# A change to a kernel

A Trainium2 kernel in raw Bass. Each change is traced through the code before it is run; then its result is given, and at the end why.

## The inputs

From the reference program:

~~~python
kernel_name = 'mk_gnn_resnorm_d4_gnn_r16_7f1e6d'
~~~

The reference program's inputs, by name, type and shape:

~~~text
x: float32 [3125, 256]
src: int32 [103125]
dst: int32 [103125]
edge_type_32: int32 [103125]
edge_weight: float32 [103125]
edge_weight1: float32 [103125, 1]
node_vec: float32 [3125]
L0_gnn_Wq: float32 [256, 256]
L0_gnn_bq: float32 [256]
L0_gnn_Wk: float32 [256, 256]
L0_gnn_bk: float32 [256]
L0_gnn_Wv: float32 [256, 256]
L0_gnn_bv: float32 [256]
L0_gnn_Wskip: float32 [256, 256]
L0_gnn_bskip: float32 [256]
L0_gnn_gamma: float32 [256]
L0_gnn_beta: float32 [256]
L1_gnn_bases: float32 [8, 256, 256]
L1_gnn_w_comp: float32 [32, 8]
L2_gnn_fc1_w: float32 [256, 256]
L2_gnn_attn_l1: float32 [8, 32]
L2_gnn_attn_r1: float32 [8, 32]
L2_gnn_bias1: float32 [256]
L2_gnn_fc2_w: float32 [256, 256]
L2_gnn_attn_l2: float32 [1, 256]
L2_gnn_attn_r2: float32 [1, 256]
L2_gnn_bias2: float32 [256]
L2_gnn_wb0: float32 [256, 256]
L2_gnn_bb0: float32 [256]
L2_gnn_wb1: float32 [256, 512]
L2_gnn_bb1: float32 [256]
L3_gnn_gat_w: float32 [256, 256]
L3_gnn_gat_a_src: float32 [4, 64]
L3_gnn_gat_a_tgt: float32 [4, 64]
L3_gnn_gat_b: float32 [256]
L3_gnn_ln_local_g: float32 [256]
L3_gnn_ln_local_b: float32 [256]
L3_gnn_ln_global_g: float32 [256]
L3_gnn_ln_global_b: float32 [256]
L3_gnn_ln2_g: float32 [256]
L3_gnn_ln2_b: float32 [256]
L3_gnn_in_proj_w: float32 [512, 256]
L3_gnn_conv_w: float32 [256, 4]
L3_gnn_conv_b: float32 [256]
L3_gnn_x_proj_w: float32 [48, 256]
L3_gnn_dt_proj_w: float32 [256, 16]
L3_gnn_dt_proj_b: float32 [256]
L3_gnn_A_log: float32 [256, 16]
L3_gnn_D_param: float32 [256]
L3_gnn_out_proj_w: float32 [256, 256]
L3_gnn_wl: float32 [256, 256]
L3_gnn_wg: float32 [256, 256]
L3_gnn_ff1_w: float32 [512, 256]
L3_gnn_ff1_b: float32 [512]
L3_gnn_ff2_w: float32 [256, 512]
L3_gnn_ff2_b: float32 [256]
~~~

## The kernel

This version passes the check below. Parts that the changes do not touch are left out, as marked.

~~~python
from contextlib import ExitStack
import concourse.bass as bass
from concourse import mybir
F32 = mybir.dt.float32
I32 = mybir.dt.int32
BF16 = mybir.dt.bfloat16
ALU = mybir.AluOpType
ACT = mybir.ActivationFunctionType
X = mybir.AxisListType.X
P = 128
N = 3125
E = 103125
F = 256
T = (N + P - 1) // P
NP = T * P
RELS = 32
BASES = 8
EP = 125
EC = E // EP
HIST_HI, HIST_LO = 50, 64
HB = 32
EC_PAD = 832
S = 8
# ... lines 24 to 27 left out
WORDS = 5
META = WORDS * S
# ... lines 30 to 35 stand in the diff
    def __init__(self, eng, sem, base=0):
        self.eng, self.sem, self.base, self.n = eng, sem, base, 0
    def add(self, ins):
        ins.then_inc(self.sem, 1)
        self.n += 1
    def wait(self):
        self.eng.wait_ge(self.sem, self.base + self.n)
    def do(self, ins):
        self.add(ins)
        self.wait()
def new_steps(eng, sem):
    eng.sem_clear(sem)
    return Steps(eng, sem)
# ... lines 49 to 54 left out
def on_all(vec, n=P):
    return rows_of(vec).to_broadcast([n, vec.shape[0]])
def prime(pool, dr, spare, sem):
    pool.dma_start(spare[:], dr["info"][0:1, :]).then_inc(sem, 16)
def tile_loop(nc, eng, first, end):
    return nc.Fori(first, end, engines=(eng.engine,), head_slot={eng.engine: 0})
# ... lines 61 to 63 left out
def count_edges(nc, io, dr, runs, runs_stored):
    with ExitStack() as ctx:
        def sb(name, shape, dt=F32):
            return ctx.enter_context(nc.sbuf_tensor(name, shape, dt))
        names = ["e_pads", "e_loaded", "e_iota", "e_steps", "e_casts", "e_hot0", "e_hot1", "e_summed0", "e_summed1",
                 "e_zeroed", "e_hist", "e_counts", "e_packed", "e_runs", "e_stored"]
        sems = {n[2:]: nc.alloc_semaphore(n) for n in names}
# ... lines 71 to 81 left out
        iota = sb("e_io", [EP, HIST_LO], BF16)
# ... lines 83 to 95 left out
                sp.dma_start(tile[:, 0:EC], rows).then_inc(sems["loaded"], 16)
                sp.dma_start(tile[0:EP - 1, EC:W], rows[1:EP, 0:RUN]).then_inc(sems["loaded"], 16)
# ... lines 98 to 109 left out
            nc.gpsimd.iota(iota_i[:], [[1, HIST_LO]], base=0, channel_multiplier=0).then_inc(sems["iota"], 1)
        @block.vector
        def _(v):
            st = Steps(v, sems["steps"])
# ... lines 114 to 116 left out
            v.wait_ge(sems["iota"], 1)
            st.do(nc.vector.tensor_copy(iota[:], iota_i[:]))
            v.wait_ge(sems["loaded"], 16 * 7)
# ... lines 120 to 142 left out
            act.wait_ge(sems["loaded"], 16 * 7)
# ... lines 144 to 160 left out
            pe.wait_ge(sems["steps"], 1)
# ... lines 162 to 175 left out
def order_nodes(nc, io, dr, runs_stored):
    with ExitStack() as ctx:
        def sb(name, shape, dt=F32):
            return ctx.enter_context(nc.sbuf_tensor(name, shape, dt))
        names = ["n_pad", "n_degrees", "n_loaded", "n_iota", "n_steps", "n_starts", "n_stored", "n_reloaded", "n_keys",
                 "n_keys_stored", "n_info", "n_scattered", "n_limits", "n_signs", "n_placed"]
        sems = {n[2:]: nc.alloc_semaphore(n) for n in names}
        deg_all = sb("n_degall", [P, NP])
        junk = sb("n_junk", [P, NP], BF16)
# ... lines 185 to 187 left out
        deg, start, key, nv = (sb("n_" + k, [P, T]) for k in ("deg", "start", "key", "nv"))
# ... lines 189 to 192 left out
        info = sb("n_infosb", [P, T, 4], I32)
        cnt = sb("n_cnt", [P, 4])
        lane_i, col_i = sb("n_lanei", [P, 1], I32), sb("n_coli", [P, P], I32)
        lane, col, tri = sb("n_lane", [P, 1]), sb("n_col", [P, P]), sb("n_tri", [P, P])
# ... lines 197 to 216 left out
                sp.wait_ge(sems["keys"], 1)
                sp.dma_start(dr["keys"].rearrange(by_col, p=P), key[:]).then_inc(sems["keys_stored"], 16)
# ... lines 219 to 223 left out
        def _(pool):
            nc.gpsimd.memset(nv[:], 1.0e30).then_inc(sems["pad"], 1)
            nc.gpsimd.iota(lane_i[:], [[0, 1]], base=0, channel_multiplier=1).then_inc(sems["iota"], 1)
            nc.gpsimd.iota(col_i[:], [[1, P]], base=0, channel_multiplier=0).then_inc(sems["iota"], 1)
            nc.gpsimd.iota(node_i[:], [[P, T]], base=0, channel_multiplier=1).then_inc(sems["iota"], 1)
            pool.wait_ge(sems["info"], 4)
            for t in range(T):
                pool.wait_ge(sems["placed"], t + 1)
                pool.indirect_dma_start(out=dr["info"], in_=info[:, t, :], in_offset=None,
                                        out_offset=bass.IndirectOffsetOnAxis(ap=place[:, t:t + 1], axis=0)
# ... lines 234 to 236 left out
        def _(v):
            st = Steps(v, sems["steps"])
            v.wait_ge(sems["iota"], 3)
# ... lines 240 to 247 left out
            v.wait_ge(sems["loaded"], 16 * 4)
            st.do(v.tensor_tensor_scan(cum[:], row[:], zero[:], 0.0, ALU.add, ALU.add))
            v.tensor_tensor(cum[:], cum[:], row[:], ALU.subtract).then_inc(sems["starts"], 1)
            v.tensor_tensor(key[:], key[:], nv[:], ALU.add).then_inc(sems["keys"], 1)
            def others(t):
                own = deg[:, t:t + 1]
                lo, hi = t * P, (t + 1) * P
                if t:
                    st.add(v.tensor_scalar(junk[:, 0:lo], deg_all[:, 0:lo], own, 0.0, ALU.is_ge, ALU.add,
                                           accum_out=cnt[:, 0:1]))
                else:
                    st.add(v.memset(cnt[:, 0:1], 0.0))
                if t < T - 1:
                    st.add(v.tensor_scalar(junk[:, hi:NP], deg_all[:, hi:NP], own, 0.0, ALU.is_gt, ALU.add,
                                           accum_out=cnt[:, 1:2]))
                else:
                    st.add(v.memset(cnt[:, 1:2], 0.0))
            def own_tile(t):
                own = deg[:, t:t + 1]
                block_of = deg_all[:, t * P:(t + 1) * P]
                st.do(v.tensor_scalar(junk[:, 0:P], block_of, own, 0.0, ALU.is_gt, ALU.add, accum_out=cnt[:, 2:3]))
                st.do(v.scalar_tensor_tensor(junk[:, 0:P], block_of, own, tri[:], ALU.is_equal, ALU.mult,
                                             accum_out=cnt[:, 3:4]))
            def rank(t):
                own_tile(t)
                if by_act(t):
                    v.wait_ge(sems["signs"], acts(t + 1))
                    st.do(v.scalar_tensor_tensor(cnt[:, 0:1], signs[:, t, 0:1], float(NP - P), signs[:, t, 1:2],
# ... lines 276 to 278 left out
                else:
                    others(t)
                    st.wait()
                    st.do(v.tensor_reduce(total[:], cnt[:, 0:4], X, ALU.add))
# ... lines 283 to 286 left out
            v.tensor_copy(info[:, :, 0], node_i[:]).then_inc(sems["info"], 1)
# ... lines 288 to 295 stand in the diff
        def _(act):
            act.wait_ge(sems["degrees"], 32)
            act.wait_ge(sems["limits"], 2)
            for t in range(T):
                if by_act(t):
# ... lines 301 to 303 left out
                    for k, (lo, hi, limit) in enumerate(((0, t * P, at_least), ((t + 1) * P, NP, above))):
                        if lo < hi:
                            act.activation(sign[turn % 2][:, lo:hi], deg_all[:, lo:hi], ACT.Sign, bias=limit[:, t:t + 1],
                                           accum_out=signs[:, t, k:k + 1]).then_inc(sems["signs"], 1)
    finish(nc, list(sems.values()))
def fetch_nodes(nc, io, dr, kp, pr):
    with ExitStack() as ctx:
        def sb(name, shape, dt=F32):
            return ctx.enter_context(nc.sbuf_tensor(name, shape, dt))
        names = ["f_loaded", "f_steps", "f_zero", "f_pad", "f_iota"]
        sems = {n[2:]: nc.alloc_semaphore(n) for n in names}
        first = sb("f_first", [1, T], I32)
        tile_i, tile_no = sb("f_tilei", [1, T], I32), sb("f_tileno", [1, T])
        per_i = sb("f_per", [1, 3, T], I32)
        per = sb("f_perf", [1, 3, T])
# ... lines 319 to 326 left out
        def _(sp):
            with nc.allow_non_contiguous_dma(reason="records of four words"):
                sp.dma_start(kp["info"][:], dr["info"].rearrange("(t p) w -> p t w", p=P)).then_inc(sems["loaded"], 16)
                sp.dma_start(first[:], dr["info"].rearrange("(t p) w -> p w t", p=P)[0:1, 2, :]
                             ).then_inc(sems["loaded"], 16)
            sp.wait_ge(sems["loaded"], 32)
        @block.gpsimd
        def _(pool):
            nc.gpsimd.iota(i1[:], [[1, P]], base=0, channel_multiplier=0).then_inc(sems["iota"], 1)
            nc.gpsimd.iota(i2[:], [[0, 1]], base=0, channel_multiplier=1).then_inc(sems["iota"], 1)
            nc.gpsimd.iota(i3[:], [[1, S]], base=0, channel_multiplier=0).then_inc(sems["iota"], 1)
            nc.gpsimd.iota(tile_i[:], [[1, T]], base=1, channel_multiplier=0).then_inc(sems["iota"], 1)
# ... lines 339 to 352 left out
            st = Steps(v, sems["steps"])
# ... lines 354 to 357 left out
            v.wait_ge(sems["iota"], 4)
# ... lines 359 to 364 left out
            v.wait_ge(sems["loaded"], 32)
# ... lines 366 to 406 left out
def build_slots(nc, io, dr, kp, pr):
    with ExitStack() as ctx:
        def sb(name, shape, dt=F32):
            return ctx.enter_context(nc.sbuf_tensor(name, shape, dt))
# ... lines 411 to 413 left out
        sems = {n[2:]: nc.alloc_semaphore(n) for n in names}
        x_in = [nc.alloc_semaphore(f"b_x{t}") for t in range(T)]
# ... lines 416 to 426 left out
        xt = [[sb(f"p_xt{k}{j}", [P, 2, P]) for j in range(2)] for k in range(2)]
# ... lines 428 to 432 left out
        PER = 11
# ... lines 434 to 443 left out
            st = Steps(v, sems["steps"])
# ... lines 445 to 448 left out
                v.tensor_scalar(starts[k][:], kp["info"][:, :, 1], float(k * RUN), None, ALU.add
                                ).then_inc(sems["tables"], 1)
            st.add(v.tensor_scalar(edge[:], kp["info"][:, :, 1], float(W), None, ALU.add))
# ... lines 452 to 481 left out
                v.wait_ge(sems["made"], 2 * t + 1)
# ... lines 483 to 485 left out
                v.wait_ge(sems["made"], 2 * t + 2)
# ... lines 487 to 584 left out
                        pe.wait_ge(sems["xt"], 2 * (t - 2) + k + 1)
# ... lines 586 to 591 left out
                    pe.wait_ge(sems["xt"], 2 * t + k + 1)
# ... lines 593 to 609 left out
                        act.wait_ge(sems["made"], 2 * (t - 2) + k + 1)
                    act.wait_ge(sems["turned"], 2 * t + k + 1)
                    act.activation(xt[k][j][:], ps_t[k][j], ACT.Copy).then_inc(sems["xt"], 1)
# ... lines 613 to 620 left out
    finish(nc, [*sems.values(), *x_in, pr["loaded"]])
# ... lines 622 to 639 left out
    v.tensor_scalar(small[:, 8:9], small[:, 7:8], EPS, None, ALU.add).then_inc(sems["variance"], 1)
def normal_apply(v, st, sems, small, out, src, n, gain=None, offset=None):
    v.wait_ge(sems["root"], n)
# ... lines 643 to 650 left out
    act.wait_ge(sems["variance"], n)
    act.activation(small[:, 9:10], small[:, 8:9], ACT.Sqrt).then_inc(sems["root"], 1)
# ... lines 653 to 685 left out
        self.before, self.pairs = code >> TAIL_BITS, count >> 1
# ... lines 687 to 703 left out
        self.pairs, self.tail = later >> 1, later & 1
# ... lines 705 to 727 left out
def visit(eng, kp, t, chunk, in_first=None):
# ... lines 729 to 749 left out
        def sb(name, shape, dt=F32):
            return ctx.enter_context(nc.sbuf_tensor(f"{layer}_{name}", shape, dt))
        def sem(name):
            s = nc.alloc_semaphore(f"{layer}_{name}")
            all_sems.append(s)
            return s
# ... lines 756 to 758 left out
        begun, folded = sem("begun"), sem("folded")
        pace, steps, logits_ready, probs_ready = sem("pace"), sem("steps"), sem("logits_ready"), sem("probs_ready")
        loaded, rows_ready, written, xt_ready = sem("loaded"), sem("rows_ready"), sem("written"), sem("xt_ready")
        turned, made, pre_gelu, gelu_done = sem("turned"), sem("made"), sem("pre_gelu"), sem("gelu_done")
        new_x, ended, summed, added = sem("new_x"), sem("ended"), sem("summed"), sem("added")
        probs_in = sem("probs_in")
        sems = {"stats": sem("stats"), "variance": sem("variance"), "root": sem("root")}
# ... lines 766 to 779 left out
            own = sb("own", [P, 8])
        logit, logit2 = sb("logit", [P, S + 1, h]), sb("logit2", [P, S, h])
        prob = ps_prob[:, 0:(S + 1) * h].rearrange("p (s h) -> p s h", h=h)
        top, new_top, den, part = (sb(n, [P, h]) for n in ("top", "newtop", "den", "part"))
# ... lines 784 to 791 left out
        xt, ht = sb("xt", [P, 2, P]), sb("ht", [P, 2, P])
        stage = sb("stage", [P, F + HN])
        node = sb("node", [P, 2], I32)
# ... lines 795 to 956 left out
                st.add(v.tensor_copy(node[:, 0:1], kp["info"][:, bass.ds(t, 1), 0]))
# ... lines 958 to 978 left out
            def tile(t, first):
                w = Visit(v, kp, t)
                st = new_steps(v, steps)
                st.add(v.memset(top[:], LOW))
                st.add(v.tensor_copy(own[:] if layer == "conv" else own[:, 0:H],
                                     tile_of(kp["a"], t) if layer == "conv" else
                                     kp["er"][:, bass.ds(t, 1), 0:H].rearrange("p a h -> p (a h)")))
                st.wait()
                v.sem_inc(begun, 1)
                logits(st, w, 0, 0)
                if not first:
                    n = st.n
                    end_tile(st, t - 1, w.chunks)
                    v.sem_inc(ended, 1)
                    assert st.n - n == END, (layer, 2, st.n - n)
                if not pe_sums:
                    st.do(v.memset(den[:], 0.0))
                weigh(st, w, 0, 0)
                if not first:
                    finish_tile(st, t - 1, 0)
                logits(st, w, 0, 1)
                if not first:
                    finish_tile(st, t - 1, 1)
                weigh(st, w, 0, 1)
                if not first:
                    finish_tile(st, t - 1, 2)
                done = PRO if first else TILE
                assert st.n == done + 2 * PER, (layer, 3, st.n, done, PER)
                def chunk(w, a, b):
                    st = new_steps(v, steps)
                    logits(st, w, a, b)
                    weigh(st, w, a, b)
                    assert st.n == PER, (layer, 0, st.n)
                    v.sem_inc(ended, 1)
                v.sem_inc(ended, 1)
                with v.If(w.pairs > 1):
                    with v.Fori(1, w.pairs) as a:
                        chunk(w, a, 0)
                        chunk(w, a, 1)
                with v.If(w.tail > 0):
                    chunk(w, w.pairs, TAIL_BUF)
# ... lines 1020 to 1133 left out
def count_pairs(nc, dr, kp):
    G, HALF = P // D8, P // D8 // 2
    with ExitStack() as ctx:
        def sb(name, shape, dt=F32):
            return ctx.enter_context(nc.sbuf_tensor("c_" + name, shape, dt))
        names = ["iota", "made_iota", "record_in", "turned", "taken", "steps", "hot0", "hot1", "summed0", "summed1",
                 "counted", "freed", "stored0", "stored1", "pace"]
        sems = {n: nc.alloc_semaphore("c_" + n) for n in names}
# ... lines 1142 to 1145 left out
        number, base = sb("number", [P, STRETCH], BF16), sb("base", [P, 1])
        part_i = sb("parti", [P, G], I32)
        rest, key = sb("rest", [P, G, 2], BF16), sb("key", [P, G, 2], BF16)
# ... lines 1149 to 1170 left out
                sp.wait_ge(sems["turned"], r)
# ... lines 1172 to 1174 left out
            nc.gpsimd.iota(number_i[:], [[1, STRETCH]], base=0, channel_multiplier=0).then_inc(sems["iota"], 1)
            nc.gpsimd.iota(lane_i[:], [[0, 1]], base=0, channel_multiplier=1).then_inc(sems["iota"], 1)
        @block.vector
        def _(v):
            st = Steps(v, sems["steps"])
            st.add(v.memset(zero[:], 0.0))
            st.add(v.memset(tiny[:], TINY))
            v.wait_ge(sems["iota"], 2)
# ... lines 1183 to 1187 left out
                st = new_steps(v, sems["steps"])
                v.wait_ge(sems["turned"], r + 1)
# ... lines 1190 to 1219 left out
                             ).then_inc(sems["turned"], 1)
# ... lines 1221 to 1251 left out
        def _(act):
            act.sem_inc(sems["freed"], COUNT_BANKS)
            act.wait_ge(sems["made_iota"], 1)
            def store(t):
                act.wait_ge(sems["freed"], COUNT_BANKS * (t + 2))
                act.dma_start(dr["pairs"][t].rearrange("(g d) (m r) -> (d m) g r", d=D8, r=STRETCH),
# ... lines 1258 to 1271 left out
def dense_layer(nc, io, dr, kp):
# ... lines 1273 to 1280 left out
    with ExitStack() as ctx:
        def sb(name, shape, dt=F32):
# ... lines 1283 to 1289 stand in the diff
        vec = {n: sb("v_" + n, [P, w]) for n, w in (("L2_gnn_bias2", F), ("L3_gnn_gat_a_src", F),
# ... lines 1291 to 1294 left out
        el_row, el_low = sb("elrow", [P, NP]), sb("ellow", [P, NP])
        er_part = sb("erpart", [P, T])
        diag = [sb(f"diag{k}", [P, P]) for k in range(2)]
        pairs = [sb(f"pairs{k}", [P, NP]) for k in range(2)]
        logit = [sb(f"logit{k}", [P, NP]) for k in range(2)]
        room = kp["b"][:].rearrange("p t f -> p (t f)")
        weight = [room[:, k * NP:(k + 1) * NP] for k in range(2)]
        flipped = sb("flipped", [P, NP])
        top, lift = ([sb(f"{n}{k}", [P, 1]) for k in range(2)] for n in ("top", "lift"))
        minus_half = sb("minushalf", [P, 1])
        part, tmp = sb("part", [P, 1]), sb("tmp", [P, F])
# ... lines 1306 to 1309 left out
        xt = sb("xt", [P, 2, P])
# ... lines 1311 to 1318 left out
        def _(sp):
            sp.dma_start(table[:], dr["gat2"].rearrange("(h p) w -> p h w", p=P)).then_inc(sems["table_in"], 16)
            for n in vec:
                flat = io[n] if len(io[n].shape) == 1 else io[n].rearrange("a b -> (a b)")
                sp.dma_start(vec[n][:, 0:F], on_all(flat)).then_inc(sems["loaded"], 16)
            sp.dma_start(w_gat[:, :, 0:F], halves(io["gat"])).then_inc(sems["loaded"], 16)
            for t in range(T):
                if t > 1:
                    sp.wait_ge(sems["masked"], t - 1)
                sp.dma_start(pairs[t % 2][:], dr["pairs"][t]).then_inc(pairs_in[t % 2], 16)
        @block.gpsimd
        def _(pool):
            def scatter(t):
                k = t % 3
                pool.wait_ge(sems["rows_ready"], t + 1)
                pool.indirect_dma_start(out=dr["gat3"], in_=stage[k][:], in_offset=None,
                                        out_offset=bass.IndirectOffsetOnAxis(ap=kp["info"][:, t, 0:1], axis=0)
                                        ).then_inc(written[k], 16)
# ... lines 1337 to 1342 stand in the diff
            def base(t):
# ... lines 1344 to 1346 left out
                nc.gpsimd.tensor_tensor(a, a, vec["L2_gnn_bias2"][:], ALU.add).then_inc(sems["based"], 1)
            def root(t):
                pool.wait_ge(sems["variance"], t + 1)
                st.do(nc.gpsimd.tensor_scalar(small[t % 2][:, 9:10], small[t % 2][:, 7:8], EPS, None, ALU.add))
                nc.gpsimd.tensor_tensor(small[t % 2][:, 8:9], small[t % 2][:, 9:10], minus_half[:], ALU.pow
                                        ).then_inc(sems["root"], 1)
# ... lines 1353 to 1358 stand in the diff
                if t + 2 < T:
                    base(t + 2)
# ... lines 1361 to 1364 left out
        def _(v):
            st = Steps(v, sems["steps"])
# ... lines 1367 to 1376 left out
            v.wait_ge(sems["loaded"], 16 * LOADS)
            for k in range(2):
                for i, name in enumerate(("L3_gnn_gat_a_src", "L3_gnn_gat_a_tgt")):
                    st.do(v.tensor_tensor(tmp[:], w_gat[:, k, 0:F], vec[name][:, 0:F], ALU.mult))
                    st.do(v.tensor_reduce(w_gat[:, k, F + i * HN:F + (i + 1) * HN],
                                          tmp[:].rearrange("p (h d) -> p h d", h=HN), X, ALU.add))
            v.sem_inc(sems["folded"], 1)
            v.wait_ge(sems["el_kept"], 2 * GROUPS)
            def mask(t):
                z, x = logit[t % 2], pairs[t % 2]
# ... lines 1387 to 1401 left out
                v.wait_ge(sems["based"], t + 1)
# ... lines 1403 to 1406 left out
                v.sem_inc(sems["variance"], 1)
            def new_rows(t):
                k = t % 2
                if t > 2:
                    v.wait_ge(sems["rows_ready"], t - 2)
                    v.wait_ge(written[t % 3], 32 * (t // 3))
                v.wait_ge(sems["root"], t + 1)
                st.do(v.tensor_scalar(cur[t % 3][:], out[k][:], small[k][:, 6:7], small[k][:, 8:9], ALU.subtract, ALU.mult))
                v.sem_inc(sems["new_x"], 1)
# ... lines 1416 to 1425 left out
        def _(act):
            def keep_el(g):
                first, end = part_of(g)
# ... lines 1429 to 1441 left out
            def keep_group(t, g):
                first, end = part_of(g)
# ... lines 1444 to 1450 left out
                act.wait_ge(sems["turned"], t + 1)
                act.activation(xt[:], ps_t, ACT.Copy).then_inc(sems["xt"], 1)
# ... lines 1453 to 1476 left out
        def _(pe):
# ... lines 1478 to 1486 left out
            def flip(n):
                t, g = n // GROUPS, n % GROUPS
                first, end = part_of(g)
# ... lines 1490 to 1497 left out
            def sum_group(n):
                t, g = n // GROUPS, n % GROUPS
                first, end = part_of(g)
# ... lines 1501 to 1503 left out
                for h in range(first, end):
# ... lines 1505 to 1507 left out
            def turn_rows(t):
                pe.wait_ge(sems["new_x"], t + 1)
                transposed(pe, ps_t, cur[t % 3], ident).then_inc(sems["turned"], 1)
            def project(t):
                pe.wait_ge(sems["xt"], t + 1)
                if t:
                    pe.wait_ge(sems["rows_ready"], t)
                product(pe, ps_row, xt, w_gat).then_inc(sems["made"], 1)
# ... lines 1516 to 1531 left out
    return normal_apply(v, st, sems, small, out, src, sems["roots_before"] + sems["roots_asked"], gain, offset)
# ... lines 1533 to 1538 stand in the diff
        def sem(name):
            s = nc.alloc_semaphore("rel_" + name)
            all_sems.append(s)
            return s
        all_sems = []
        indexed, gathered, spread, released = (
            [sem(f"{n}{b}") for b in range(3)] for n in ("indexed", "gathered", "spread", "released"))
        loaded, iota_made, zeroed, cleared = sem("loaded"), sem("iota"), sem("zeroed"), sem("cleared")
        record_in, record_taken = sem("record_in"), sem("record_taken")
        record_turned, decoded = sem("record_turned"), sem("decoded")
        hot_turned, hot_in, weights_made, weighed = sem("hot_turned"), sem("hot_in"), sem("weights_made"), sem("weighed")
# ... lines 1550 to 1555 stand in the diff
        record, words = sb("record", [C, J, 3 * S]), sb("words", [C, 3, P])
        coming, norm = sb("coming", [P, C], I32), sb("norm", [P, C])
# ... lines 1558 to 1564 left out
        spares = [sb(f"spare{b}", [1, 4], I32) for b in range(4)]
        small, out, cur, tmp = sb("small", [P, 12]), sb("out", [P, F]), sb("cur", [P, F]), sb("tmp", [P, F])
# ... lines 1567 to 1575 stand in the diff
        ps_hot = bank[5][:].rearrange("p (i c) -> p i c", i=4)
        ps_made, weight = bank[6][:, 0:C * BASES], bank[6][:, C * BASES:2 * C * BASES]
        ps_end = bank[7]
# ... lines 1579 to 1592 stand in the diff
                             io["L1_gnn_w_comp"]).then_inc(loaded, 16)
            def load_record(r):
                sp.dma_start(record[:], dr["slots"][bass.ds(r * 2, 2) if not isinstance(r, int) else slice(0, 2)
                                                    ].rearrange("k (g d) w -> (k g) d w", d=J)[:, :, 2 * S:5 * S]
                             ).then_inc(record_in, 16)
# ... lines 1598 to 1613 stand in the diff
            limit = pool.to_reg(NP - 1)
            def gather(w, a, b):
# ... lines 1616 to 1619 left out
                for g in range(S):
                    pool.indirect_dma_start(
                        out=rows[b][:, g, :], out_offset=None, in_=dr["x1"],
                        in_offset=bass.IndirectOffsetOnAxis(ap=index[b][:, g:g + 1], axis=0),
                        bounds_check=limit, oob_is_err=False).then_inc(gathered[b], 16)
            def scatter(t):
                pool.wait_ge(rows_ready, t + 2)
                pool.sem_inc(pace, 1)
                pool.indirect_dma_start(out=dr["gat1"], in_=stage[:], in_offset=None,
                                        out_offset=bass.IndirectOffsetOnAxis(ap=node[:, 0:1], axis=0)
# ... lines 1630 to 1644 left out
        def _(v):
            st = Steps(v, steps)
# ... lines 1647 to 1657 stand in the diff
                v.wait_ge(record_turned, r + 2)
                v.wait_ge(hot_turned, r + 1)
# ... lines 1660 to 1665 left out
                v.tensor_tensor(hot[:], over_dims(ps_record[:, 2, :], RELS), over_slots(kind_no[:], C), ALU.is_equal
# ... lines 1667 to 1683 left out
            def node_sums(st, t):
                v.wait_ge(summed, t + 1)
# ... lines 1686 to 1728 stand in the diff
                decode(w.records + a + 1)
                hand_index(0, 0, w.uses(a, 0))
# ... lines 1731 to 1739 stand in the diff
                with v.If(w.tail > 0):
                    tail(w)
# ... lines 1742 to 1746 left out
            for k in range(2):
                for i, name in enumerate((left, right)):
                    st.do(v.tensor_tensor(tmp[:], fc1[:, k, 0:F], name[:], ALU.mult))
# ... lines 1750 to 1767 stand in the diff
            def take_record(r):
# ... lines 1769 to 1785 left out
            def finish_tile(t):
                root_of(act, sems, small, t + 1)
                act.wait_ge(turned, t + 1)
                act.activation(xt[:], ps_t, ACT.Copy).then_inc(xt_ready, 1)
                act.activation(tile_of(kp["x"], t), cur[:], ACT.Copy)
                act.wait_ge(made, t + 1)
                act.wait_ge(written, 16 + 16 * t)
                act.activation(stage[:], ps_end[:, 0:F + HN], ACT.Copy)
                act.activation(kp["er"][:, bass.ds(t, 1), 0:HN].rearrange("p a h -> p (a h)"),
                               ps_end[:, F + HN:wide], ACT.Copy).then_inc(rows_ready, 1)
            def tile(t, before):
                w = Visit(act, kp, t)
                take_record(w.records + 1)
                if before is not None:
                    take_sums(before, w.before, w.tails)
                take_hot(w.records + 1)
                if before is not None:
                    finish_tile(before)
                with act.If(w.pairs > 1):
                    with act.Fori(1, w.pairs) as a:
                        take_record(w.records + a + 1)
                        take_hot(w.records + a + 1)
                with act.If(w.tail > 0):
                    take_record(w.records + w.pairs + 1)
                    take_hot(w.records + w.pairs + 1)
# ... lines 1811 to 1819 left out
        def _(pe):
# ... lines 1821 to 1872 left out
            def pair(w, a, t=None, before=None):
                r = w.records + a
                turn_record(r + 1)
                if before is not None:
                    apply_bases(before, 0)
                add_chunk(w, a, 0, t)
                if before is not None:
                    apply_bases(before, 1)
                turn_hot(r + 1)
                pe.wait_ge(spread[1], w.uses(a, 1) + 1)
                make_weights(r + 1)
                add_chunk(w, a, 1)
                if before is not None:
                    finish_tile(before)
# ... lines 1887 to 1892 left out
            def tile(t, before):
                w = Visit(pe, kp, t)
                pair(w, 0, t, before)
                with pe.If(w.pairs > 1):
                    with pe.Fori(1, w.pairs) as a:
                        pair(w, a)
                with pe.If(w.tail > 0):
                    tail(w)
# ... lines 1901 to 1912 left out
def attend_and_scan(nc, io, dr, kp):
    H, D, NS, R = 4, F // 4, 16, 16
    width = F + H
    with ExitStack() as ctx:
        def sb(name, shape, dt=F32):
            return ctx.enter_context(nc.sbuf_tensor("m_" + name, shape, dt))
        def sem(name):
            s = nc.alloc_semaphore("m_" + name)
            all_sems.append(s)
            return s
# ... lines 1923 to 1939 left out
        acc, own = sb("acc", [P, F]), sb("own", [P, 8])
        logit, logit2 = sb("logit", [P, S + 1, H]), sb("logit2", [P, S, H])
        top, new_top, den, part = (sb(n, [P, H]) for n in ("top", "newtop", "den", "part"))
# ... lines 1943 to 1948 left out
        cv, one = sb("cv", [P, 2, P]), sb("one", [P, 1])
# ... lines 1950 to 2075 left out
            def tile(t, has_front, ahead):
                w = Stay(pe, kp, t)
                if has_front:
                    front(t + 1)
                sum_slots(w, 0, FIRST_BUF)
                sum_states(t, has_front)
                if ahead:
                    project(t + 2)
                sum_slots(w, 0, SECOND)
                flow_out(t)
                stay(pe, w, sum_slots)
# ... lines 2087 to 2158 left out
            def tile(t, has_front, ahead):
                w = Stay(act, kp, t)
                if ahead:
                    load_rows(t + 2)
                exp(w, 0, FIRST_BUF)
                if has_front:
                    keep_dbc(t + 1)
                    write_bc(t + 1)
                decay(t)
                if has_front:
                    soft(t + 1)
                exp(w, 0, SECOND)
                if has_front:
                    spread_bc(t + 1)
                if ahead:
                    turn(t + 2)
                    gates(t + 2)
                store(t)
                stay(act, w, exp)
# ... lines 2178 to 2293 left out
            def tile(t, front, ahead, before):
                w = Stay(v, kp, t)
                g = new_steps(v, g_steps)
                g.add(v.memset(den[:], 0.0))
                g.add(v.memset(top[:], LOW))
                g.add(v.tensor_copy(own[:, 0:H], kp["er"][:, bass.ds(t, 1), 0:H].rearrange("p a h -> p (a h)")))
                g.wait()
                v.sem_inc(begun, 1)
                assert g.n == G_PRO
                logits(g, w, 0, FIRST_BUF)
                weigh(g, w, 0, FIRST_BUF, before)
                st = new_steps(v, sems["steps"])
                scan(st, t, 0)
                outflow(st, t, 0)
                scan(st, t, 1)
                outflow(st, t, 1)
                logits(g, w, 0, SECOND)
                weigh(g, w, 0, SECOND)
                assert g.n == G_PRO + 2 * G_PER - 1, g.n
                if front:
                    front_soft_out(st, t + 1)
                if ahead:
                    front_conv(st, t + 2)
                finish_y(st, t)
                assert not front or st.n == PER - (0 if ahead else CONV), ("scan", "PER", st.n)
                def chunk(w, j, b):
                    g = new_steps(v, g_steps)
                    logits(g, w, j, b)
                    weigh(g, w, j, b)
                    assert g.n == G_PER, g.n
                    v.sem_inc(begun, 1)
                stay(v, w, chunk)
                g = new_steps(v, g_steps)
                g.add(v.tensor_copy(tile_of(kp["den"], t), den[:]))
                g.add(v.tensor_copy(tile_of(kp["top"], t), top[:]))
                g.wait()
                v.sem_inc(begun, 1)
# ... lines 2331 to 2345 left out
def join(nc, io, dr, kp, result):
# ... lines 2347 to 2349 left out
    with ExitStack() as ctx:
        def sb(name, shape, dt=F32):
            return ctx.enter_context(nc.sbuf_tensor("j_" + name, shape, dt))
# ... lines 2353 to 2500 left out
        def _(v):
# ... lines 2502 to 2557 left out
            def out_rows(st, i, n):
                tiles = bass.ds(i * B, B)
# ... lines 2560 to 2565 left out
                st.add(v.tensor_copy(node[:], kp["info"][:, tiles, 0]))
                normalise(st, n + 2, o, h, done="out_ready")
            both_sides(st, 0, 0)
            with tile_loop(nc, v, 0, T // B - 1) as i:
                st = new_steps(v, sems["steps"])
# ... lines 2571 to 2573 left out
            st = new_steps(v, sems["steps"])
# ... lines 2575 to 2577 left out
def network(nc, io, result):
    def scratch(name, shape, dt=F32):
        return nc.dram_tensor("scratch_" + name, shape, dt).ap()
    dr = {
        "indeg": scratch("indeg", (NP,)), "outdeg": scratch("outdeg", (NP,)), "starts": scratch("starts", (NP,)),
        "keys": scratch("keys", (NP,)), "info": scratch("info", (NP, 4), I32),
        "runs": scratch("runs", (E, 2 * RUN), I32), "slots": scratch("slots", (CHUNKS_MAX + 6, P, META)),
        "kv": scratch("kv", (NP, 2 * F)), "x1": scratch("x1", (NP, F)),
# ... lines 2586 to 2592 stand in the diff
        runs_stored = nc.alloc_semaphore("runs_stored")
# ... lines 2594 to 2596 left out
    with ExitStack() as ctx:
        def sb(name, shape, dt=F32):
            return ctx.enter_context(nc.sbuf_tensor("k_" + name, shape, dt))
        kp = {
            "info": sb("info", [P, T, 4], I32), "x": sb("x", [P, T, F]), "a": sb("a", [P, T, F]),
# ... lines 2602 to 2607 left out
        with ExitStack() as projections:
            def held(name, shape):
                return projections.enter_context(nc.sbuf_tensor("p_" + name, shape, F32))
            pr = {"x": held("xall", [P, T, F]), "w": held("w", [P, 2, 4 * F]), "bias": held("bias", [P, 4 * F]),
                  "loaded": nc.alloc_semaphore("p_loaded")}
# ... lines 2613 to 2653 left out
~~~

## The check

Each version is built for the chip and then run in the instruction-level simulator with its race detector on. The run must end, and the outputs must be finite and agree with the reference within bounds. A version can fail by a data race, a semaphore race, a deadlock, NaN or inf, wrong values, a read of memory that it has not written, or a refusal by the build. The simulator fills memory that was never written with NaN and refuses most reads of bytes that still belong to an earlier tile.

## Change 1, to the kernel above

~~~diff
--- before.py
+++ after.py
@@ -30,6 +30,7 @@
 CHUNKS_MAX = 2 * ((E + E // P + (RUN - 1) * T) // RUN + T + 1)
 FAR = 1.0e6
 LOW = -1.0e30
+PAST = 3.0e38
 EPS = 1e-5
 assert E == EP * EC and HIST_HI * HIST_LO == NP and EC_PAD % (2 * HB) == 0
 class Steps:
@@ -288,8 +289,7 @@
             v.wait_ge(sems["reloaded"], 16)
             v.tensor_copy(info[:, :, 1], start[:]).then_inc(sems["info"], 1)
             v.tensor_copy(info[:, :, 2], deg[:]).then_inc(sems["info"], 1)
-            v.wait_ge(sems["keys"], 1)
-            v.tensor_copy(info[:, :, 3].bitcast(F32), key[:]).then_inc(sems["info"], 1)
+            v.memset(info[:, :, 3], 0).then_inc(sems["info"], 1)
             for t in range(4, T):
                 rank(t)
         @block.scalar
@@ -1283,7 +1283,7 @@
             return ctx.enter_context(nc.sbuf_tensor("d_" + name, shape, dt))
         names = ["loaded", "table_in", "steps", "diag", "spread", "el_kept", "pairs_in0", "pairs_in1", "base_steps",
                  "masked", "topped", "weights0", "weights1", "flipped", "kept", "group_sum", "sum_taken",
-                 "new_x", "turned", "xt", "made", "rows_ready", "written0", "written1", "written2", "folded", "based", "variance", "root"]
+                 "new_x", "turned", "xt", "made", "rows_ready", "written0", "written1", "written2", "ranked", "folded", "based", "variance", "root"]
         sems = {n: nc.alloc_semaphore("d_" + n) for n in names}
         pairs_in, weights = ([sems[f"{n}{k}"] for k in range(2)] for n in ("pairs_in", "weights"))
         written = [sems[f"written{k}"] for k in range(3)]
@@ -1337,6 +1337,10 @@
                 pool.indirect_dma_start(out=dr["scan_x"], in_=cur[k][:], in_offset=None,
                                         out_offset=bass.IndirectOffsetOnAxis(ap=kp["info"][:, t, 3:4], axis=0)
                                         ).then_inc(written[k], 16)
+            for t in range(T):
+                pool.indirect_dma_start(out=kp["info"][:, t, 3:4], out_offset=None, in_=dr["ranks"],
+                                        in_offset=bass.IndirectOffsetOnAxis(ap=kp["info"][:, t, 0:1], axis=0),
+                                        bounds_check=NP - 1, oob_is_err=False).then_inc(sems["ranked"], 16)
             st = Steps(pool, sems["base_steps"])
             st.do(nc.gpsimd.memset(minus_half[:], -0.5))
             pool.wait_ge(sems["loaded"], 16 * LOADS)
@@ -1353,6 +1357,7 @@
             base(0)
             base(1)
             root(0)
+            pool.wait_ge(sems["ranked"], 16 * T)
             for t in range(T):
                 if t + 1 < T:
                     root(t + 1)
@@ -1533,6 +1538,7 @@
 def relation_layer(nc, io, dr, kp):
     J, C = P // S, 2 * S
     HN, wide = 8, F + 16
+    OTHERS = NP - P
     with ExitStack() as ctx:
         def sb(name, shape, dt=F32):
             return ctx.enter_context(nc.sbuf_tensor("rel_" + name, shape, dt))
@@ -1550,6 +1556,7 @@
         taken, summed, steps, folded = sem("taken"), sem("summed"), sem("steps"), sem("folded")
         new_x, turned, xt_ready, made = sem("new_x"), sem("turned"), sem("xt_ready"), sem("made")
         rows_ready, written, pace, pace_pe = sem("rows_ready"), sem("written"), sem("pace"), sem("pace_pe")
+        ends_set, ranked, ranks_stored = sem("ends_set"), sem("ranked"), sem("ranks_stored")
         sems = {"stats": sem("stats"), "variance": sem("variance"), "root": sem("root")}
         bases = sb("bases", [P, BASES, 2, F])
         comp = sb("comp", [P, 4 * BASES])
@@ -1567,9 +1574,11 @@
         left, right = sb("left", [P, F]), sb("right", [P, F])
         fc1 = sb("fc1", [P, 2, wide])
         xt, stage, node = sb("xt", [P, 2, P]), sb("stage", [P, F + HN]), sb("node", [P, 2], I32)
-        key_all, node_all = sb("keyall", [P, NP]), sb("nodeall", [P, NP], I32)
-        behind, junk = sb("behind", [P, NP], BF16), sb("junk", [P, NP], BF16)
-        mine, tally = sb("mine", [P, 2]), sb("tally", [P, 2])
+        keys = sb("keys", [P, OTHERS + NP + OTHERS])
+        key_own, ranks = sb("keyown", [P, T]), sb("ranks", [P, T], I32)
+        junk = sb("junk", [P, OTHERS], BF16)
+        no_i, no, tri = sb("noi", [P, P + 1], I32), sb("no", [P, P + 1]), sb("tri", [P, P])
+        mine, tally = sb("mine", [P, 1]), sb("tally", [P, 4])
         bank = [ctx.enter_context(nc.psum_tensor(f"rel_ps{k}", [P, 512], F32)) for k in range(8)]
         ps_sums = bank[0:4]
         ps_record = bank[4][:, 0:3 * C].rearrange("p (w c) -> p w c", w=3)
@@ -1579,14 +1588,14 @@
         ps_t = ps_end[:, 0:F].rearrange("p (k c) -> p k c", k=2)
         as_heads = "p (h d) -> p h d"
         LOADS = 4 + BASES + 4
-        START, END = 13, 12
+        START, END = 15, 12
         block = ctx.enter_context(nc.Block())
         @block.sync
         def _(sp):
             for tile, name in ((left, "L2_gnn_attn_l1"), (right, "L2_gnn_attn_r1")):
                 sp.dma_start(tile[:], on_all(io[name].rearrange("a b -> (a b)"))).then_inc(loaded, 16)
             sp.dma_start(fc1[:, :, 0:F], halves(io["fc1"])).then_inc(loaded, 16)
-            sp.dma_start(key_all[:], on_all(dr["keys"])).then_inc(loaded, 16)
+            sp.dma_start(keys[:, OTHERS:OTHERS + NP], on_all(dr["keys"])).then_inc(loaded, 16)
             sp.wait_ge(cleared, 1)
             for i in range(4):
                 sp.dma_start(comp[i * RELS:(i + 1) * RELS, i * BASES:(i + 1) * BASES],
@@ -1598,16 +1607,23 @@
             load_record(0)
             for b in range(BASES):
                 sp.dma_start(bases[:, b, :, :], halves(io["L1_gnn_bases"][b])).then_inc(loaded, 16)
+            with nc.allow_non_contiguous_dma(reason="one word per node"):
+                sp.dma_start(key_own[:], dr["keys"].rearrange("(t p) -> p t", p=P)).then_inc(ranks_stored, 16)
             last = sp.value_load(kp["sched"][0:1, RECORDS, T:T + 1], min_val=1, max_val=CHUNKS_MAX // 2)
             with tile_loop(nc, sp, 1, last + 1) as r:
                 sp.wait_ge(record_taken, r)
                 load_record(r)
+            sp.wait_ge(ranked, T)
+            with nc.allow_non_contiguous_dma(reason="one word per node"):
+                sp.dma_start(dr["ranks"].rearrange("(t p) a -> p (t a)", p=P), ranks[:]).then_inc(ranks_stored, 16)
+            sp.wait_ge(ranks_stored, 32)
         @block.gpsimd
         def _(pool):
             nc.gpsimd.iota(lane_i[:], [[0, 1]], base=0, channel_multiplier=1).then_inc(iota_made, 1)
             nc.gpsimd.iota(kind_i[:], [[1, RELS]], base=0, channel_multiplier=0).then_inc(iota_made, 1)
             nc.gpsimd.iota(node_i[:], [[1, J]], base=0, channel_multiplier=0).then_inc(iota_made, 1)
-            nc.gpsimd.iota(node_all[:], [[1, NP]], base=0, channel_multiplier=0).then_inc(iota_made, 1)
+            nc.gpsimd.iota(no_i[:, 0:P], [[1, P]], base=0, channel_multiplier=0).then_inc(iota_made, 1)
+            nc.gpsimd.iota(no_i[:, P:P + 1], [[0, 1]], base=0, channel_multiplier=1).then_inc(iota_made, 1)
             prime(pool, dr, spares[3], written)
             for b in range(3):
                 prime(pool, dr, spares[b], gathered[b])
@@ -1647,11 +1663,13 @@
             v.memset(comp[:], 0.0).then_inc(cleared, 1)
             for b in range(3):
                 v.memset(rows[b][:], 0.0).then_inc(zeroed, 1)
-            v.wait_ge(iota_made, 4)
+            v.wait_ge(iota_made, 5)
             st.add(v.tensor_scalar(lane_i[:], lane_i[:], 3, None, ALU.logical_shift_right))
             st.add(v.tensor_copy(kind_no[:], kind_i[:]))
             st.add(v.tensor_copy(node_no[:], node_i[:]))
+            st.add(v.tensor_copy(no[:], no_i[:]))
             st.wait()
+            st.add(v.tensor_scalar(tri[:], no[:, 0:P], no[:, P:P + 1], None, ALU.is_lt))
             st.do(v.tensor_copy(lane[:], lane_i[:]))
             st.do(v.tensor_scalar(mask[:], node_no[:], lane[:], None, ALU.is_equal))
             def decode(r):
@@ -1686,43 +1704,50 @@
                 st.do(v.scalar_tensor_tensor(out[:], ps_end[:, 0:F], 0.0, tile_of(kp["x"], t), ALU.max, ALU.add))
                 normal_stats(v, st, sems, small, out[:])
             def rank_key(st, t, place):
+                first = OTHERS + t * P
+                own = keys[:, bass.ds(first, P)]
                 if place == 0:
-                    st.add(v.tensor_copy(mine[:, 0:1], kp["info"][:, bass.ds(t, 1), 3].bitcast(F32)))
-                    st.do(v.tensor_copy(mine[:, 1:2], kp["info"][:, bass.ds(t, 1), 0]))
-                    st.add(v.tensor_scalar(behind[:], node_all[:], mine[:, 1:2], None, ALU.is_gt))
+                    st.do(v.tensor_copy(mine[:], key_own[:, bass.ds(t, 1)]))
+                    st.add(v.tensor_scalar(junk[:], keys[:, bass.ds(first - OTHERS, OTHERS)], mine[:], 0.0, ALU.is_le,
+                                           ALU.add, accum_out=tally[:, 0:1]))
                 elif place == 1:
-                    st.add(v.tensor_scalar(junk[:], key_all[:], mine[:, 0:1], -1.0, ALU.is_le, ALU.add,
-                                           accum_out=tally[:, 0:1]))
+                    st.wait()
+                    st.add(v.tensor_scalar(junk[:], keys[:, bass.ds(first + P, OTHERS)], mine[:], 0.0, ALU.is_lt,
+                                           ALU.add, accum_out=tally[:, 1:2]))
                 else:
-                    st.do(v.scalar_tensor_tensor(junk[:], key_all[:], mine[:, 0:1], behind[:], ALU.is_equal, ALU.mult,
-                                                 accum_out=tally[:, 1:2]))
-                    st.do(v.tensor_tensor(kp["info"][:, bass.ds(t, 1), 3], tally[:, 0:1], tally[:, 1:2], ALU.subtract))
+                    st.do(v.tensor_scalar(junk[:, 0:P], own, mine[:], 0.0, ALU.is_lt, ALU.add,
+                                          accum_out=tally[:, 2:3]))
+                    st.do(v.scalar_tensor_tensor(junk[:, 0:P], own, mine[:], tri[:], ALU.is_equal, ALU.mult,
+                                                 accum_out=tally[:, 3:4]))
+                    st.do(v.tensor_reduce(mine[:], tally[:], X, ALU.add))
+                    v.tensor_copy(ranks[:, bass.ds(t, 1)], mine[:]).then_inc(ranked, 1)
+                    v.wait_ge(ranked, t + 1)
             def new_rows(st, t):
                 v.wait_ge(written, 16 + 16 * t)
-                st.add(v.tensor_copy(node[:, 0:1], mine[:, 1:2]))
+                st.add(v.tensor_copy(node[:, 0:1], kp["info"][:, bass.ds(t, 1), 0]))
                 v.wait_ge(rows_ready, t + 1)
                 st.do(normal_apply(v, st, sems, small, cur[:], out[:], t + 1))
                 v.sem_inc(new_x, 1)
-            def pair(w, a, t=None):
+            def pair(w, a, st=None, t=None, before=None):
                 r = w.records + a
-                st = new_steps(v, steps) if t is not None else None
                 spread_out(w, a, 0)
                 decode(r + 1)
                 hand_index(0, 0, w.uses(a, 0) + 1)
                 hand_index(TAIL_BUF, 0, w.tails)
                 spread_out(w, a, 1)
+                if before is not None:
+                    node_sums(st, before)
                 if t is not None:
-                    node_sums(st, t)
                     rank_key(st, t, 0)
                 weigh(r + 1)
                 if t is not None:
                     rank_key(st, t, 1)
-                    new_rows(st, t)
+                if before is not None:
+                    new_rows(st, before)
                 hand_index(1, 1, w.uses(a, 1) + 1)
                 if t is not None:
                     st.wait()
                     rank_key(st, t, 2)
-                    assert st.n == END, st.n
             def tail(w):
                 a = w.pairs
                 spread_out(w, a, TAIL_BUF)
@@ -1731,9 +1756,9 @@
                 hand_index(1, 1, w.uses(a, 1))
                 weigh(w.records + a + 1)
                 hand_index(TAIL_BUF, 0, w.tails + 1)
-            def tile(t, before):
+            def tile(st, t, before):
                 w = Visit(v, kp, t)
-                pair(w, 0, before)
+                pair(w, 0, st, t, before)
                 with v.If(w.pairs > 1):
                     with v.Fori(1, w.pairs) as a:
                         pair(w, a)
@@ -1750,18 +1775,20 @@
                     st.do(v.tensor_reduce(fc1[:, k, F + i * HN:F + (i + 1) * HN],
                                           tmp[:].rearrange(as_heads, h=HN), X, ALU.add))
             v.sem_inc(folded, 1)
+            for part in (keys[:, 0:OTHERS], keys[:, OTHERS + NP:]):
+                v.memset(part, PAST).then_inc(ends_set, 1)
             assert st.n == START, st.n
             weigh(0)
-            tile(0, None)
+            v.wait_ge(ends_set, 2)
+            v.wait_ge(ranks_stored, 16)
+            tile(st, 0, None)
             with tile_loop(nc, v, 1, T) as t:
-                tile(t, t - 1)
+                st = new_steps(v, steps)
+                tile(st, t, t - 1)
+                assert st.n == END, st.n
             st = new_steps(v, steps)
             node_sums(st, T - 1)
-            rank_key(st, T - 1, 0)
-            rank_key(st, T - 1, 1)
             new_rows(st, T - 1)
-            st.wait()
-            rank_key(st, T - 1, 2)
         @block.scalar
         def _(act):
             act.sem_inc(rows_ready, 1)
@@ -2586,7 +2613,7 @@
         "gat1": scratch("gat1", (NP, F + 8)), "gat2": scratch("gat2", (NP, F + 1)),
         "gat3": scratch("gat3", (NP, F + 4)), "scan_x": scratch("scan_x", (NP, F)),
         "scan_y": scratch("scan_y", (NP, F)), "bc": scratch("bc", (32, P)),
-        "pairs": scratch("pairs", (T, P, NP)),
+        "pairs": scratch("pairs", (T, P, NP)), "ranks": scratch("ranks", (NP, 1), I32),
     }
     with ExitStack() as ctx:
         runs = ctx.enter_context(nc.sbuf_tensor("e_runs_sb", [EP, EC, 2 * RUN], I32))
~~~

### Trace

1. Hunks in order.
- Constant `PAST = 3.0e38`.
- `order_nodes`: info column 3 becomes a memset of 0; `v.wait_ge(sems["keys"], 1)` goes.
- `dense_layer`: semaphore `ranked`; 25 indirect gathers from `dr["ranks"]` into `kp["info"][:, t, 3:4]`; a pool wait for 16 * T before the main loop.
- `relation_layer`: `OTHERS`; semaphores `ends_set`, `ranked`, `ranks_stored`; buffers `keys`, `key_own`, `ranks`, `no_i`, `no`, `tri`, resized `junk`, `mine`, `tally`; `START` 15; key load moved into the middle of `keys`; `key_own` load; ranks store; fifth iota; `tri` built; new `rank_key`; `pair` and `tile` pass `st`, `t`, `before`; the epilogue loses its ranking.
- `network`: scratch `ranks` (NP, 1), I32.

2. Info record. Increments of `info` are node copy, start, deg and memset: 4, which meets `pool.wait_ge(sems["info"], 4)`. Does the removed wait cover anything else? It guarded only the vector read of `key`, which is gone. `sp` keeps its own `sp.wait_ge(sems["keys"], 1)` before storing. A memset of 0 on an I32 view in SBUF is legal. This place holds.

3. Window arithmetic. T = 25, NP = 3200, OTHERS = 3072, and `keys` is 9344 wide with real keys at 3072..6271.
- t = 0: first = 3072. Left window 0..3071 is all PAST; right window 3200..6271 holds keys of tiles 1..24.
- t = 12: first = 4608. Left window 1536..4607: 1536 PAST, then 1536 keys of tiles 0..11. Right window 4736..7807: 1536 keys, then 1536 PAST.
- t = 24: first = 6144. Left window 3072..6143 holds all earlier keys; right window 6272..9343 is all PAST and ends exactly at 9344.
Each window stays inside the tensor.

4. Does the new sum equal the old rank? Earlier tiles count keys <= own, later tiles keys < own, the own tile keys < own plus equal keys where `tri` is 1. `tri` is `no[:, 0:P] < no[:, P:P + 1]`, so column number < lane, meaning earlier nodes. The old value was count(<=) - 1 minus equal keys behind, the same stable rank. Padding keys carry 1e30, below 3e38, so PAST counts for neither `is_le` nor `is_lt`. The counts stay under 3200, exact in fp32, and convert to I32 in the copy. The values agree.

5. Node order. The old code paired `key_all` columns with an iota of node numbers, so `dr["keys"]` is in node order. `key_own` reads it as `(t p) -> p t`, lane p of tile t being node 128t + p; `ranks` is stored through the same mapping. The dense gather indexes by `kp["info"][:, t, 0:1]`, the node number. The rank of each sorted row is therefore looked up by its own node. Closed by that index.

6. First writes before reads. Ends: two memsets, `v.wait_ge(ends_set, 2)`. `key_own`: `ranks_stored` reaches 16, waited by the vector engine. Could the later ranks store fill that count early? That store is issued only after `sp.wait_ge(ranked, T)`, and `ranked` rises only after the vector passed its wait, so the full 16 belongs to the load. The Trainium skill's DMA page says only the full increment proves the data landed; both waits use full multiples. The middle of `keys` is load 4 of 16: left, right, fc1, keys, 4 comp, 8 bases, matching `LOADS`. The vector wait on `loaded` is in left out lines, yet the folding reads `fc1`, `left` and `right` after it.

7. Iota. Increments: lane, kind, node, two into `no_i`, making 5; the vector waits 5. `no` is copied and waited before `tri`; `tri` is added before `st.do(lane)`, whose wait covers it. START rises by two adds, 13 to 15. Correct.

8. Vector hazards. The Trainium skill's Vector page warns that DRAIN does not protect a same-engine read of a fresh `[P, 1]` scalar. Here `mine` is written with `st.do` and so waited. The place 0 pass writes `junk` and `tally[:, 0:1]`; place 1 starts with `st.wait()` before reusing `junk`. Before place 2, `st.wait()` runs in `pair`. Each own-tile pass is a `do`. `tensor_reduce` overwrites `mine` after all readers finished, and `ranks` is copied with `ranked`, waited at t + 1. The next tile may then rewrite `mine`.

9. Step counts. The new ranking adds 2 + 1 + 3 = 6. The old one added 3 + 1 + 2 = 6. END stays 12, with node_sums and new_rows unchanged in count. In tile 0, `st` runs from 15 to 21. `new_steps` then clears at t = 1: is any increment outstanding? The last step is the waited reduce, and chunk pairs pass no `st`. At a middle trip the same holds, counting 0 to 12. After the loop the epilogue clears, runs node_sums and new_rows, and ends on a `do`. Whether another engine waits on `steps` is in left out lines.

10. `new_rows` copies the node from `kp["info"][:, bass.ds(t, 1), 0]`, the form already used in the attention layer; for the epilogue t = 24. `written` is still waited first, so the scatter no longer reads `node`.

11. Deadlock? `sp` issues `key_own` before its record loop; the vector needs it before tile 0 and `sp` needs nothing of tile 0 to issue it. At the end `ranked` reaches 25 through tile 0 and loop trips 1..24, freeing the store, then `ranks_stored` 32. No cycle.

12. Dense gathers. `dr["ranks"]` is complete, since `sp.wait_ge(ranks_stored, 32)` ends an earlier block's stream. All 25 gathers share one semaphore, but only the total of 400 is waited, before the loop that scatters with column 3. Indices are column 0, targets column 3: disjoint bytes. Is a sorted row out of bounds? Nodes are 0..3199, bound 3199. `base` and `root` before that wait do not touch column 3. The bound is a plain integer where the relation layer uses `pool.to_reg`; a builder matter that the Trainium skill does not say.

13. Space in the relation layer. Removed 12800 + 12800 + 6400 + 6400 + 16 = 38416 bytes per partition. Added 37376 + 200 + 6144 + 1032 + 512 + 20 = 45284. Growth is about 6.9 KB; the total cannot be formed, since many buffers are in left out lines. This remains an open risk only.

14. Weighing. Rank values, counts, write-before-read and semaphore order all check. The riskiest new access is the gather into column 3 followed by its use as scatter index, closed by `pool.wait_ge(sems["ranked"], 16 * T)`. Residual doubt lies in SBUF room and the integer bound. The forecast is that this version passes.

Verdict before the run: it passes the check (chance of passing: 80 in 100).

### Result

The version passed the check. It also gave the right result on a Trainium2 chip.

## Why change 1 passed

A near version failed with a data race:

~~~text
RaceCondition: Single-core race (core 0)
WRITE(rel_junk) without proper synchronization with prior op WRITE(rel_junk) which is DVE instruction #2902, but this WRITE is only synchronized with DVE instructions through #2901.
[cut]
~~~

From that version to this one:

~~~diff
--- before.py
+++ after.py
@@ -1712,4 +1712,5 @@
                                            ALU.add, accum_out=tally[:, 0:1]))
                 elif place == 1:
+                    st.wait()
                     st.add(v.tensor_scalar(junk[:], keys[:, bass.ds(first + P, OTHERS)], mine[:], 0.0, ALU.is_lt,
                                            ALU.add, accum_out=tally[:, 1:2]))
~~~

The weak place is the scratch `junk` between places 0 and 1 of `rank_key`. In the kernel before the change, place 0 wrote `behind` and place 1 wrote `junk`, so those two passes did not share a buffer, and the last write of `junk`, in place 2, was an `st.do`. The change drops `behind`: place 0 now writes all 3072 columns of `junk` through `st.add`, which increments `steps` without waiting, and place 1 writes the same columns. `weigh(r + 1)` runs in between.

In this version place 1 opens with `st.wait()`, so the first write has completed. `st.wait()` in `pair` does the same before place 2, whose two writes of `junk` are each an `st.do`.

The near version differs only by that missing line. Its message names two writes of `rel_junk` on DVE, the earlier being #2902 with synchronization only through #2901; the pair is likely places 0 and 1.

The deciding rule comes from the message: queue order on the Vector engine does not order two writes for the checker. The Trainium skill's Vector page says DRAIN does not make a same-engine read-after-write safe; it does not say this of two writes. Nothing reads `junk`, so harm on a chip from the missing line is unlikely; not run.

The trace in hindsight. Step 8 decided it: "place 1 starts with `st.wait()` before reusing `junk`", the very line whose absence raced. The recount agrees: windows end at 9344, START is 13 plus 2, the ranking keeps 6 steps, and 45284 against 38416 bytes is 6868 more. The result settles the two doubts left open, the SBUF room of step 13 and the integer `bounds_check=NP - 1` of step 12. Step 4 on the padding keys and step 5 on the node order of `dr["keys"]` rested partly on left-out lines, as did step 6 for the vector wait on `loaded` and step 9 for other waiters on `steps`. The last step ranked the gather into column 3 as riskiest; the near version's run points at `junk`.

To carry over. When a change lets two unwaited Vector passes share a throwaway output that used to be two buffers, check that a wait on the first pass's completion stands before the second write, even if nothing reads the buffer.
